# Causal masking of the layer-0 attention probabilities moved to GpSimd after the exponential, with the slot-row scatters interleaved into the same Pool loop

A Trainium2 kernel in raw Bass, reviewed for correctness before it was run.

## The reference

~~~python
import numpy as np
import jax
import jax.numpy as jnp
def _softmax(x, axis=-1):
    return jax.nn.softmax(x, axis=axis)
def _gelu(x):
    return jax.nn.gelu(x, approximate=True)
def _silu(x):
    return jax.nn.silu(x)
def _sigmoid(x):
    return jax.nn.sigmoid(x)
def _layernorm(x, axis=-1, eps=1e-05):
    m = jnp.mean(x, axis=axis, keepdims=True)
    v = jnp.var(x, axis=axis, keepdims=True)
    return (x - m) / jnp.sqrt(v + eps)
def _scatter_add(tgt, idx, src, axis=0):
    return tgt.at[idx].add(src)
def _segment_sum(src, seg, n):
    return jax.ops.segment_sum(src, seg, n)
kernel_name = 'mk_recurrent_d2_jaxref_r8_dc5f8d'
def setup_inputs(seed: int=0):
    np.random.seed(seed)
    _w = jnp.asarray
    def _L0_attn_setup():
        import jax, jax.numpy as jnp
        import numpy as np
        D_MODEL = 128
        NUM_HEADS = 16
        D_K = D_MODEL // NUM_HEADS
        BATCH, SEQ = (2, 256)
        key = jax.random.key(seed)
        k = jax.random.split(key, 5)
        std = np.sqrt(2.0 / (D_MODEL + D_MODEL)).astype(np.float32)
        return {'x': jax.random.normal(k[0], (BATCH, SEQ, D_MODEL), dtype=jnp.float32), 'WQ': jax.random.normal(k[1], (D_MODEL, D_MODEL), dtype=jnp.float32) * std, 'WK': jax.random.normal(k[2], (D_MODEL, D_MODEL), dtype=jnp.float32) * std, 'WV': jax.random.normal(k[3], (D_MODEL, D_MODEL), dtype=jnp.float32) * std, 'WO': jax.random.normal(k[4], (D_MODEL, D_MODEL), dtype=jnp.float32) * std}
    _L0_attn_in = _L0_attn_setup()
    def _L0_ffn_setup():
        import jax, jax.numpy as jnp
        import numpy as np
        W_SCALE = 0.02
        TOP_K = 2
        key = jax.random.key(seed)
        ks = jax.random.split(key, 5)
        B, S, H, I, E = (2, 128, 128, 512, 8)
        return {'x': jax.random.normal(ks[0], (B, S, H), dtype=jnp.float32), 'gate': jax.random.normal(ks[1], (H, E), dtype=jnp.float32) * W_SCALE, 'experts_w1': jax.random.normal(ks[2], (E, H, I), dtype=jnp.float32) * W_SCALE, 'experts_w2': jax.random.normal(ks[3], (E, I, H), dtype=jnp.float32) * W_SCALE, 'experts_w3': jax.random.normal(ks[4], (E, H, I), dtype=jnp.float32) * W_SCALE}
    _L0_ffn_in = _L0_ffn_setup()
    def _L1_attn_setup():
        import jax, jax.numpy as jnp
        import numpy as np
        import math
        LN_EPS = 1e-05
        def _layernorm(h, gamma, beta):
            mu = jnp.mean(h, axis=-1, keepdims=True)
            var = jnp.var(h, axis=-1, keepdims=True)
            return (h - mu) * jax.lax.rsqrt(var + LN_EPS) * gamma + beta
        key = jax.random.key(seed)
        ks = jax.random.split(key, 6)
        B, S, D = (4, 512, 128)
        x = jax.random.normal(ks[0], (B, S, D), dtype=jnp.float32)
        W_omega = jax.random.normal(ks[1], (D, D), dtype=jnp.float32) / math.sqrt(D)
        b_omega = jnp.zeros((D,), dtype=jnp.float32)
        log_scale = jnp.full((D,), math.log(0.1), dtype=jnp.float32)
        ln_gamma = jnp.ones((4 * D,), dtype=jnp.float32)
        ln_beta = jnp.zeros((4 * D,), dtype=jnp.float32)
        W1 = jax.random.normal(ks[2], (2 * D, 4 * D), dtype=jnp.float32) / math.sqrt(4 * D)
        b1 = jnp.zeros((2 * D,), dtype=jnp.float32)
        W2 = jax.random.normal(ks[3], (D, 2 * D), dtype=jnp.float32) / math.sqrt(2 * D)
        b2 = jnp.zeros((D,), dtype=jnp.float32)
        return {'x': x, 'W_omega': W_omega, 'b_omega': b_omega, 'log_scale': log_scale, 'ln_gamma': ln_gamma, 'ln_beta': ln_beta, 'W1': W1, 'b1': b1, 'W2': W2, 'b2': b2}
    _L1_attn_in = _L1_attn_setup()
    def _L1_ffn_setup():
        import jax, jax.numpy as jnp
        import numpy as np
        B, L, M = (4, 256, 128)
        G, E = (8, 8)
        CAP_FACTOR = 2.0
        def _ffn_size(m, widening=8.0):
            f = int(widening * m) * 2 // 3
            return f + (8 - f) % 8
        H = _ffn_size(M)
        def _gating_top2(logits, C):
            Gd, Sd, Ed = logits.shape
            raw = jax.nn.softmax(logits, axis=-1)
            idx1 = jnp.argmax(raw, axis=-1)
            m1 = jax.nn.one_hot(idx1, Ed, dtype=logits.dtype)
            gate1 = jnp.sum(raw * m1, axis=-1)
            rest = raw * (1.0 - m1)
            idx2 = jnp.argmax(rest, axis=-1)
            m2 = jax.nn.one_hot(idx2, Ed, dtype=logits.dtype)
            gate2 = jnp.sum(rest * m2, axis=-1)
            p1 = jnp.cumsum(m1, axis=-2) - m1
            m1 = m1 * (p1 < C).astype(m1.dtype)
            p1 = jnp.sum(p1 * m1, axis=-1)
            m1_flat = jnp.sum(m1, axis=-1)
            m1_count = jnp.sum(m1, axis=-2)
            p2 = jnp.cumsum(m2, axis=-2) - m2 + m1_count[:, None, :]
            m2 = m2 * (p2 < C).astype(m2.dtype)
            p2 = jnp.sum(p2 * m2, axis=-1)
            m2_flat = jnp.sum(m2, axis=-1)
            gate1 = gate1 * m1_flat
            gate2 = gate2 * m2_flat
            c1 = (gate1[..., None] * jax.nn.one_hot(idx1, Ed, dtype=jnp.float32))[..., None] * jax.nn.one_hot(p1.astype(jnp.int32), C, dtype=jnp.float32)[:, :, None, :]
            c2 = (gate2[..., None] * jax.nn.one_hot(idx2, Ed, dtype=jnp.float32))[..., None] * jax.nn.one_hot(p2.astype(jnp.int32), C, dtype=jnp.float32)[:, :, None, :]
            combine = (c1 + c2).astype(logits.dtype)
            dispatch = (combine != 0).astype(logits.dtype)
            return (dispatch, combine)
        key = jax.random.key(seed)
        k0, k1, k2, k3, k4 = jax.random.split(key, 5)
        return {'inputs': jax.random.normal(k0, (B, L, M), jnp.float32), 'router_w': jax.random.normal(k1, (M, E), jnp.float32) * 0.02, 'w0_kernel': jax.random.normal(k2, (E, M, H), jnp.float32) * 0.02, 'w1_kernel': jax.random.normal(k3, (E, M, H), jnp.float32) * 0.02, 'wo_kernel': jax.random.normal(k4, (E, H, M), jnp.float32) * 0.02}
    _L1_ffn_in = _L1_ffn_setup()
    _d = {'L0_attn_x': _L0_attn_in['x'], 'L0_attn_WQ': _L0_attn_in['WQ'], 'L0_attn_WK': _L0_attn_in['WK'], 'L0_attn_WV': _L0_attn_in['WV'], 'L0_attn_WO': _L0_attn_in['WO'], 'L0_ffn_gate': _L0_ffn_in['gate'], 'L0_ffn_experts_w1': _L0_ffn_in['experts_w1'], 'L0_ffn_experts_w2': _L0_ffn_in['experts_w2'], 'L0_ffn_experts_w3': _L0_ffn_in['experts_w3'], 'L1_attn_W_omega': _L1_attn_in['W_omega'], 'L1_attn_b_omega': _L1_attn_in['b_omega'], 'L1_attn_log_scale': _L1_attn_in['log_scale'], 'L1_attn_ln_gamma': _L1_attn_in['ln_gamma'], 'L1_attn_ln_beta': _L1_attn_in['ln_beta'], 'L1_attn_W1': _L1_attn_in['W1'], 'L1_attn_b1': _L1_attn_in['b1'], 'L1_attn_W2': _L1_attn_in['W2'], 'L1_attn_b2': _L1_attn_in['b2'], 'L1_ffn_router_w': _L1_ffn_in['router_w'], 'L1_ffn_w0_kernel': _L1_ffn_in['w0_kernel'], 'L1_ffn_w1_kernel': _L1_ffn_in['w1_kernel'], 'L1_ffn_wo_kernel': _L1_ffn_in['wo_kernel']}
    _x0 = _d['L0_attn_x']
    _d['L0_attn_x'] = jax.random.normal(jax.random.fold_in(jax.random.key(seed), 1), (2, 1024, 128), dtype=_x0.dtype)
    del _x0
    return _d
def reference(L0_attn_x, L0_attn_WQ, L0_attn_WK, L0_attn_WV, L0_attn_WO, L0_ffn_gate, L0_ffn_experts_w1, L0_ffn_experts_w2, L0_ffn_experts_w3, L1_attn_W_omega, L1_attn_b_omega, L1_attn_log_scale, L1_attn_ln_gamma, L1_attn_ln_beta, L1_attn_W1, L1_attn_b1, L1_attn_W2, L1_attn_b2, L1_ffn_router_w, L1_ffn_w0_kernel, L1_ffn_w1_kernel, L1_ffn_wo_kernel):
    def _L0_attn_ref(x, WQ, WK, WV, WO):
        import jax, jax.numpy as jnp
        import numpy as np
        D_MODEL = 128
        NUM_HEADS = 16
        D_K = D_MODEL // NUM_HEADS
        BATCH, SEQ = (2, 256)
        B, S, E = x.shape
        mask = jnp.where(jnp.triu(jnp.ones((S, S), dtype=bool), k=1), -jnp.inf, 0.0).astype(x.dtype)
        def heads(W):
            return (x @ W).reshape(B, S, NUM_HEADS, D_K).transpose(0, 2, 1, 3)
        Q, K, V = (heads(WQ), heads(WK), heads(WV))
        score = jnp.einsum('bhqd,bhkd->bhqk', Q, K) / jnp.sqrt(jnp.asarray(D_K, x.dtype))
        score = score + mask
        score = score - jnp.max(score, axis=-1, keepdims=True)
        score = jnp.exp(score)
        score = score / jnp.sum(score, axis=-1, keepdims=True)
        out = jnp.einsum('bhqk,bhkd->bhqd', score, V)
        out = out.transpose(0, 2, 1, 3).reshape(B, S, E)
        return out @ WO
    def _L0_ffn_ref(x, gate, experts_w1, experts_w2, experts_w3):
        import jax, jax.numpy as jnp
        import numpy as np
        W_SCALE = 0.02
        TOP_K = 2
        E = experts_w1.shape[0]
        router_logits = jnp.einsum('bsh,he->bse', x, gate)
        routing_weights, selected = jax.lax.top_k(router_logits, TOP_K)
        routing_weights = jax.nn.softmax(routing_weights, axis=-1)
        onehot = jax.nn.one_hot(selected, E, dtype=x.dtype)
        tok_w = jnp.einsum('bsk,bske->bse', routing_weights, onehot)
        g = jnp.einsum('bsh,ehi->ebsi', x, experts_w1)
        u = jnp.einsum('bsh,ehi->ebsi', x, experts_w3)
        hid = jax.nn.silu(g) * u
        eo = jnp.einsum('ebsi,eih->ebsh', hid, experts_w2)
        out = jnp.einsum('ebsh,bse->bsh', eo, tok_w)
        return out
    def _L1_attn_ref(x, W_omega, b_omega, log_scale, ln_gamma, ln_beta, W1, b1, W2, b2):
        import jax, jax.numpy as jnp
        import numpy as np
        import math
        LN_EPS = 1e-05
        def _layernorm(h, gamma, beta):
            mu = jnp.mean(h, axis=-1, keepdims=True)
            var = jnp.var(h, axis=-1, keepdims=True)
            return (h - mu) * jax.lax.rsqrt(var + LN_EPS) * gamma + beta
        B, S, D = x.shape
        omega = jnp.einsum('bsd,ed->bse', x, W_omega) + b_omega
        position = jnp.arange(1, S + 1, dtype=x.dtype).reshape(1, S, 1)
        pos_scale = 1.0 / jnp.sqrt(position)
        omega_scaled = omega * jnp.exp(log_scale) * pos_scale
        phi = jnp.cumsum(omega_scaled, axis=1)
        cos_phi = jnp.cos(phi)
        sin_phi = jnp.sin(phi)
        cm_real = x * cos_phi
        cm_imag = x * sin_phi
        mem_real = jnp.cumsum(cm_real, axis=1) / position
        mem_imag = jnp.cumsum(cm_imag, axis=1) / position
        ret_real = mem_real * cos_phi + mem_imag * sin_phi
        ret_imag = mem_imag * cos_phi - mem_real * sin_phi
        context = jnp.concatenate([cm_real, cm_imag, ret_real, ret_imag], axis=-1)
        h = _layernorm(context, ln_gamma, ln_beta)
        h = jnp.einsum('bsd,ed->bse', h, W1) + b1
        h = jax.nn.gelu(h, approximate=False)
        h = jnp.einsum('bsd,ed->bse', h, W2) + b2
        return x + h
    def _L1_ffn_ref(inputs, router_w, w0_kernel, w1_kernel, wo_kernel):
        import jax, jax.numpy as jnp
        import numpy as np
        B, L, M = (4, 256, 128)
        G, E = (8, 8)
        CAP_FACTOR = 2.0
        def _ffn_size(m, widening=8.0):
            f = int(widening * m) * 2 // 3
            return f + (8 - f) % 8
        H = _ffn_size(M)
        def _gating_top2(logits, C):
            Gd, Sd, Ed = logits.shape
            raw = jax.nn.softmax(logits, axis=-1)
            idx1 = jnp.argmax(raw, axis=-1)
            m1 = jax.nn.one_hot(idx1, Ed, dtype=logits.dtype)
            gate1 = jnp.sum(raw * m1, axis=-1)
            rest = raw * (1.0 - m1)
            idx2 = jnp.argmax(rest, axis=-1)
            m2 = jax.nn.one_hot(idx2, Ed, dtype=logits.dtype)
            gate2 = jnp.sum(rest * m2, axis=-1)
            p1 = jnp.cumsum(m1, axis=-2) - m1
            m1 = m1 * (p1 < C).astype(m1.dtype)
            p1 = jnp.sum(p1 * m1, axis=-1)
            m1_flat = jnp.sum(m1, axis=-1)
            m1_count = jnp.sum(m1, axis=-2)
            p2 = jnp.cumsum(m2, axis=-2) - m2 + m1_count[:, None, :]
            m2 = m2 * (p2 < C).astype(m2.dtype)
            p2 = jnp.sum(p2 * m2, axis=-1)
            m2_flat = jnp.sum(m2, axis=-1)
            gate1 = gate1 * m1_flat
            gate2 = gate2 * m2_flat
            c1 = (gate1[..., None] * jax.nn.one_hot(idx1, Ed, dtype=jnp.float32))[..., None] * jax.nn.one_hot(p1.astype(jnp.int32), C, dtype=jnp.float32)[:, :, None, :]
            c2 = (gate2[..., None] * jax.nn.one_hot(idx2, Ed, dtype=jnp.float32))[..., None] * jax.nn.one_hot(p2.astype(jnp.int32), C, dtype=jnp.float32)[:, :, None, :]
            combine = (c1 + c2).astype(logits.dtype)
            dispatch = (combine != 0).astype(logits.dtype)
            return (dispatch, combine)
        Bb, Ll, Mm = inputs.shape
        S = Bb * Ll // G
        x = inputs.reshape(G, S, Mm)
        logits = jnp.einsum('GSM,ME->GSE', x, router_w)
        cap = int(CAP_FACTOR * S / E)
        C = (cap + 3) // 4 * 4
        dispatch, combine = _gating_top2(logits, C)
        expert_inputs = jnp.einsum('GSEC,GSM->EGCM', dispatch, x)
        layer_w0 = jnp.einsum('EGCM,EMH->EGCH', expert_inputs, w0_kernel)
        layer_w1 = jnp.einsum('EGCM,EMH->EGCH', expert_inputs, w1_kernel)
        hidden = jax.nn.gelu(layer_w0, approximate=True) * layer_w1
        expert_outputs = jnp.einsum('EGCH,EHM->EGCM', hidden, wo_kernel)
        out = jnp.einsum('EGCM,GSEC->GSM', expert_outputs, combine)
        return out.reshape(Bb, Ll, Mm)
    x = L0_attn_x
    xn = _layernorm(x, axis=-1)
    s = _L0_attn_ref(xn, L0_attn_WQ, L0_attn_WK, L0_attn_WV, L0_attn_WO)
    g = _silu(_L0_ffn_ref(xn, L0_ffn_gate, L0_ffn_experts_w1, L0_ffn_experts_w2, L0_ffn_experts_w3))
    x = x + s * g
    xn = _layernorm(x, axis=-1)
    s = _L1_attn_ref(xn, L1_attn_W_omega, L1_attn_b_omega, L1_attn_log_scale, L1_attn_ln_gamma, L1_attn_ln_beta, L1_attn_W1, L1_attn_b1, L1_attn_W2, L1_attn_b2)
    g = _silu(_L1_ffn_ref(xn, L1_ffn_router_w, L1_ffn_w0_kernel, L1_ffn_w1_kernel, L1_ffn_wo_kernel))
    x = x + s * g
    return x
_drawn_inputs = setup_inputs
def setup_inputs(seed=0):
    import zlib
    import numpy as np
    out = dict(_drawn_inputs(seed))
    spreads = {'L1_attn_b_omega': (0.0, 0.8),
     'L1_attn_log_scale': (-2.3025851249694824, 0.6),
     'L1_attn_ln_gamma': (1.0, 0.6),
     'L1_attn_ln_beta': (0.0, 0.8),
     'L1_attn_b1': (0.0, 0.8),
     'L1_attn_b2': (0.0, 0.8)}
    factors = {'L0_attn_WQ': 8.0,
     'L0_attn_WK': 8.0,
     'L0_attn_WV': 8.0,
     'L0_attn_WO': 8.0,
     'L0_ffn_gate': 8.0,
     'L0_ffn_experts_w1': 8.0,
     'L0_ffn_experts_w2': 8.0,
     'L0_ffn_experts_w3': 8.0,
     'L1_attn_W_omega': 8.0,
     'L1_attn_W1': 8.0,
     'L1_attn_W2': 8.0,
     'L1_ffn_router_w': 8.0,
     'L1_ffn_w0_kernel': 8.0,
     'L1_ffn_w1_kernel': 8.0,
     'L1_ffn_wo_kernel': 8.0}
    for name, (base, spread) in spreads.items():
        noise = np.random.default_rng([zlib.crc32(name.encode()), seed]).standard_normal(out[name].shape)
        drawn = base * np.exp(spread * noise) if base else spread * noise
        out[name] = jnp.asarray(drawn.astype(out[name].dtype))
    for name, factor in factors.items():
        out[name] = (out[name] * factor).astype(out[name].dtype)
    return out
~~~

## The kernel before

This version passed the check below.

Parts that the change does not touch are left out, as marked.

~~~python
from contextlib import ExitStack
import numpy as np
import concourse.bass as bass
from concourse import mybir
ALU = mybir.AluOpType
ACT = mybir.ActivationFunctionType
F32 = mybir.dt.float32
BF16 = mybir.dt.bfloat16
I32 = mybir.dt.int32
I16 = mybir.dt.int16
AX_X = mybir.AxisListType.X
P = 128
B, S, D = 2, 1024, 128
T = B * S
NT = T // P
H, DK = 16, 8
HG = 4
NG = B * (H // HG)
QT = S // P
E = 8
I0 = 512
NB0 = 2 * T // P + E
XB0, YB0 = 8, 4
assert NB0 % XB0 == 0 and XB0 % YB0 == 0
KR = 9 * DK
# ... lines 26 to 28 left out
HT = 6
HS = [(115 * min(k, 4) + 114 * max(k - 4, 0), 115 if k < 4 else 114) for k in range(HT)]
ROW = D + 2
BIG = 3.0e38
EPS = 1e-5
W_META, ID_META = D, D + 1
SCALE = float(DK) ** -0.5
C_ID, C_UP, C_LT, C_SEL, C_K128, C_BLK, C_SLOT, C_DUMP = 0, 128, 256, 384, 392, 408, 448, 576
C_GRP = 608
C_W = 624
TWO_PI = 2.0 * float(np.pi)
# ... lines 40 to 42 left out
ROUND = 12582912.0
PI_DOWN = 3.1415925
HALF_PI = float(np.float32(np.pi / 2))
# ... lines 46 to 51 left out
STAGES = [(half, kt) for half in range(2) for kt in range(QT // 2 * half + QT // 2)]
NS = len(STAGES)
# ... lines 54 to 67 left out
EXP_UNITS = exp_units(NS)
TALL = 96
CHOICE_STEPS = 13
POSITION_STEPS = 22
SPREAD_BANK = (1, 3, 0, 2)
SCATTER_AT = 4 * EXP_UNITS + 4
FIRST_TILES, LATER_TILES = (7, 4, 5, 2), (0, 6, 3, 1)
FIRST_PAIRS = 23
# ... lines 76 to 82 left out
def routing_step(k, pair):
# ... lines 84 to 90 left out
    return [("position",)] if CHOICE_STEPS + 2 <= turn < CHOICE_STEPS + 2 + POSITION_STEPS else []
def step_plan(k):
    if k < 0:
        return opening_plan()
# ... lines 95 to 128 left out
def build(nc, x, WQ, WK, WV, WO, gate, w1, w2, w3, WomT, b_om, log_scale, gamma, beta, W1T, b1, W2T, b2,
# ... lines 130 to 132 left out
    qscr = nc.dram_tensor("q_parts", (P, 3, T), BF16, kind="Internal").ap()
    kscr = nc.dram_tensor("k_parts", (P, 3, 3, T), BF16, kind="Internal").ap()
    xs0 = nc.dram_tensor("slots0", (NB0 * P, ROW), F32, kind="Internal").ap()
    dest1 = nc.dram_tensor("dest1", (SLOTS1 + 2 * T, 1), I32, kind="Internal").ap()
    ys = [nc.dram_tensor("results0", (2 * T + NB0 * P, D), F32, kind="Internal").ap(),
          nc.dram_tensor("results1", (2 * T + SLOTS1, D), F32, kind="Internal").ap()]
    with ExitStack() as ctx:
        def sb(name, shape, dt=F32):
            return ctx.enter_context(nc.sbuf_tensor(name, shape, dt))
        def sem(name):
            return ctx.enter_context(nc.semaphore(name))
        C = sb("C", [P, C_W])
# ... lines 145 to 166 left out
        AW, MW = 101 * 256, 66 * 256
        arena = sb("arena", [P, AW + MW])
        def region(at, words, dt=F32):
            a = arena[:, at:at + words]
            return a if dt is F32 else a.bitcast(dt)
        QK = region(0, 12288, BF16).rearrange("p (s j o t) -> p s j o t", s=3, j=HG, o=2)
# ... lines 173 to 178 left out
        V = region(20480, NT * H * 9).rearrange("p (n h d) -> p n h d", n=NT, h=H)
        OT = region(22784, 1024)
        mrow = region(23808, 1024, BF16).rearrange("p (s t) -> p s t", s=2)
        MP = region(24832, 1024, BF16).rearrange("p (s m c) -> p s m c", s=2, m=32)
# ... lines 183 to 211 left out
        W2T_sb = region(13440, 256).rearrange("p (c o) -> p c o", c=2)
        b2_sb = region(13696, 128)
        ew = [[region(13824 + s * 2144 + w * H1, H1) for w in range(2)] +
              [region(13824 + s * 2144 + 2 * H1, HT * D).rearrange("p (k d) -> p k d", k=HT)] for s in range(2)]
        hT1 = region(18112, 2 * HT * 512).rearrange("p (s k c) -> p s k c", s=2, k=HT)
        act1 = region(24256, 1024).rearrange("p (s c) -> p s c", s=2)
        assert 24256 + 1024 <= AW
        XT1 = region(6144, E * 512).rearrange("p (e g c) -> p e g c", e=E, g=G1)
        yb1 = region(0, 4 * 512).rearrange("p (s m d) -> p s m d", s=4, m=4)
        oh = region(18112, 8 * 512).rearrange("p (n c) -> p n c", n=8)
        iota = region(25280, 512)
        dest = region(25792, E * 4, I32)
        sums = shared[:, 0:1024].rearrange("p (a t) -> p a t", a=2)
        vecs = sb("vecs", [P, 16])
        ctxT = region(A2, 8192).rearrange("p (c t) -> p c t", c=4)
        tmpA = region(A2 + 8192, 2048)
        tmpB = region(A2 + 10240, 2048)
        cosT = region(A2 + 12288, 2048)
        sinT = region(A2 + 14336, 2048)
        h1g = region(A2 + 8192, 4096).rearrange("p (o t) -> p o t", o=2)
        banks = ctx.enter_context(nc.psum_tensor("banks", [P, 8, 512], F32))
        psE = banks[:, 0:4, :].rearrange("p (s a) c -> p s (a c)", s=2)
        psM = banks[:, 4:6, :]
        psO = banks[:, 6:8, :].rearrange("p a c -> p (a c)")
        ring_e = [banks[:, i, :] for i in range(3)]
        ring_m = [banks[:, 3 + i, :] for i in range(4)]
        O = banks[:, 7, :]
        names = """sum_ps sum_sb ld_const bc_done zeros_in tall_set half_ready sqrt0_in sqrt0_out ld_spread stacked_done sel_ps sel_a sel_d ld_proj ld_moe0 ld_posr ld_L1 pads_in pads1_in xn_ready xT_ps xT_sb proj_ps
            p1_done rem_done v_ps v_sb ld_gate lg_ps lg_sb selb_ready pre_ps pre_sb routed
            m_ready m_free e_ready e_free pv_done o_evac turned mp_ready mrow_ready mrow_in
            aT_ps aT_sb s_ps s_done rows_ready scattered blkpos_ready a_ps a_sb g_ps u_ps
            sg_done hid_done ht_ps ht_done y_ps y_done f_done gated ew_free om_ps om_done
            phi_ready abs_ready trig_done ctx_ready sq_done st_ps wprep cb_ps rb_diag rb_ps
            rb_sb h1_ps h1_pre h1_act h2_ps s1_done out_done dve_chain route_op gates_exp gates_d v_ones
            r_done p2_done mem_set zero_o x2_done wg_ps wg_done el_done sqrt_in sqrt_out
            y1_done disp_ps disp_sb oh_ready dest_in sin_done u1_ps g1_ps hid1_done act1_done gate_zero lt_ps lt_sb"""
        Z = {n: sem(n) for n in names.split()}
        ld_x = [sem(f"ld_x{i}") for i in range(2)]
        qk_store = [sem(f"qk_store{i}") for i in range(B)]
        slot_in = [sem(f"slot_in{i}") for i in range(3)]
        xb_in = [sem(f"xb_in{i}") for i in range(XB0)]
        yb_out = [sem(f"yb_out{i}") for i in range(YB0)]
        ld_y = [sem(f"ld_y_{i}") for i in range(2)]
        ld_y1 = [sem(f"ld_y1_{i}") for i in range(2)]
        w_in = [sem(f"w_in{i}") for i in range(2)]
        wo_in = [sem(f"wo_in{i}") for i in range(2)]
        y1_out = [sem(f"y1_out{i}") for i in range(4)]
        block = ctx.enter_context(nc.Block())
        def chain(eng, name):
            count = [0]
            def link(ins):
                count[0] += 1
                ins.then_inc(Z[name], 1)
                eng.wait_ge(Z[name], count[0])
            return link
# ... lines 267 to 271 left out
        def _(sp):
            for b in range(B):
                sp.dma_start(x_in[:, QT * b:QT * b + QT, :], x_t[:, QT * b:QT * b + QT, :]).then_inc(ld_x[b], 16)
            sp.dma_start(C[:, :], consts).then_inc(Z["ld_const"], 16)
            sp.dma_start(idt[:, :], ids[:, 0:2 * NT]).then_inc(Z["ld_const"], 16)
            sp.dma_start(wqkv[:, 0, :], WQ).then_inc(Z["ld_proj"], 16)
            sp.dma_start(wqkv[:, 1, :], WK).then_inc(Z["ld_proj"], 16)
            sp.dma_start(wqkv[:, 2, :], WV).then_inc(Z["ld_proj"], 16)
            sp.dma_start(wo_sb, WO).then_inc(Z["ld_proj"], 16)
            sp.dma_start(region(23808, HG * KR, I16)[0:3 * HG * DK, :], spread_rows[0:3 * HG * DK, :]).then_inc(Z["ld_spread"], 16)
            sp.wait_ge(Z["gate_zero"], 1)
            sp.dma_start(gate_sb[:, 0, 0:E], gate).then_inc(Z["ld_gate"], 16)
# ... lines 284 to 290 left out
            def load_group(g):
# ... lines 292 to 295 left out
                if g >= 3:
                    sp.wait_ge(Z["e_ready"], EXP_UNITS * (g - 2))
                sp.dma_start(QK[0:KR, slot, :, 1, :],
                             bass.AP(kscr.tensor, HG * hq * KR * T + b * S,
                                     [[T, KR], [KR * T, HG], [1, S]])).then_inc(slot_in[slot], 16)
                for j in range(HG):
                    sp.dma_start(QK[0:KR, slot, j, 0, :],
                                 bass.AP(qscr.tensor, (HG * hq + j) * DK * 3 * T + b * S,
                                         [[T, 3 * DK], [0, 3], [1, S]])).then_inc(slot_in[slot], 16)
            def load_block(c, j):
                sp.dma_start(xb0[:, c, :], xs0[bass.ds(j * P, P), :]).then_inc(xb_in[c], 16)
            store_parts(0)
            load_group(1)
            store_parts(1)
            zero_rows = region(0, 12288, I16).rearrange("p (s m t) -> p s m t", s=3, t=S)
            for s in range(3):
                sp.dma_start(zero_rows[KR:TALL, s, :, :],
                             bass.AP(spread_rows.tensor, 3 * HG * DK * 2 * HG * KR, [[0, TALL - KR], [0, 2 * HG], [1, S]])).then_inc(Z["zeros_in"], 16)
            for g in range(NG):
                sp.wait_ge(Z["mrow_ready"], 2 * (g + 1))
                if g == 0:
                    sp.wait_ge(Z["tall_set"], 6)
                for j in range(HG):
                    sp.dma_start(QK[TALL:TALL + 3, g % 3, j, 0, :], mrow[32 * j:32 * j + 3, g % 2, :]).then_inc(Z["mrow_in"], 16)
                if 2 <= g + 2 < NG:
                    load_group(g + 2)
                if g == 0:
                    sp.dma_start(xs0, pad_rows).then_inc(Z["pads_in"], 16)
                elif g == 1:
                    sp.dma_start(w1_sb.rearrange("p (e i) -> p e i", e=E), w1.rearrange("e h i -> h e i")).then_inc(Z["ld_moe0"], 16)
                elif g == 2:
                    sp.dma_start(w3_sb.rearrange("p (e i) -> p e i", e=E), w3.rearrange("e h i -> h e i")).then_inc(Z["ld_moe0"], 16)
                elif g == 3:
                    sp.dma_start(w2_sb.rearrange("p (e k h) -> p e k h", e=E, k=4),
                                 w2.rearrange("e (k p) h -> p e k h", p=P)).then_inc(Z["ld_moe0"], 16)
                elif g == 4:
                    sp.dma_start(dest1[0:SLOTS1, :].rearrange("(p j) o -> p (j o)", p=P), ids[:, 2 * NT:4 * NT]).then_inc(Z["pads1_in"], 16)
                elif g == 5:
                    sp.dma_start(ys[1][0:2 * T, :], pad_rows[0:2 * T, 0:D]).then_inc(Z["pads1_in"], 16)
                elif g == 7:
                    sp.wait_ge(Z["scattered"], 16 * 2 * NT)
                    for c in range(XB0):
                        load_block(c, c)
            sp.wait_ge(Z["pv_done"], NG * NS)
            sp.dma_start(x1, x_t).then_inc(Z["ld_posr"], 16)
            sp.dma_start(pscale, bass.AP(pos_rows.tensor, 0, [[0, P], [1, S]])).then_inc(Z["ld_L1"], 16)
            sp.dma_start(rpos, bass.AP(pos_rows.tensor, S, [[0, P], [1, S]])).then_inc(Z["ld_L1"], 16)
            sp.dma_start(iota, bass.AP(pos_rows.tensor, 2 * S, [[0, P], [1, 512]])).then_inc(Z["ld_L1"], 16)
            sp.dma_start(WomT_sb, WomT).then_inc(Z["ld_L1"], 16)
            sp.dma_start(W1g, W1T.rearrange("(c p) o -> p c o", p=P)).then_inc(Z["ld_L1"], 16)
            sp.dma_start(W2T_sb, W2T.rearrange("(c p) o -> p c o", p=P)).then_inc(Z["ld_L1"], 16)
            sp.dma_start(b2_sb, bass.AP(b2.tensor, 0, [[0, P], [1, D]])).then_inc(Z["ld_L1"], 16)
            sp.dma_start(vecs[:, 0:1], b_om.rearrange("(p o) -> p o", o=1)).then_inc(Z["ld_L1"], 16)
            sp.dma_start(vecs[:, 1:2], log_scale.rearrange("(p o) -> p o", o=1)).then_inc(Z["ld_L1"], 16)
            sp.dma_start(vecs[:, 2:6], gamma.rearrange("(c p) -> p c", p=P), allow_slow_non_contiguous=True).then_inc(Z["ld_L1"], 16)
            sp.dma_start(vecs[:, 6:10], beta.rearrange("(c p) -> p c", p=P), allow_slow_non_contiguous=True).then_inc(Z["ld_L1"], 16)
            sp.dma_start(vecs[:, 10:12], b1.rearrange("(c p) -> p c", p=P), allow_slow_non_contiguous=True).then_inc(Z["ld_L1"], 16)
            with sp.Fori(0, NB0 // XB0 - 1) as i:
                for c in range(XB0):
# ... lines 355 to 367 left out
                    sp.dma_start(ew[s][w], k[e, :, :]).then_inc(w_in[s], 16)
                if e >= 2:
                    sp.wait_ge(Z["ew_free"], e - 1)
                sp.dma_start(ew[s][2][0:115, 0:4, :],
                             wok[e, 0:460, :].rearrange("(k p) m -> p k m", p=115)).then_inc(wo_in[s], 16)
                sp.dma_start(ew[s][2][0:114, 4:6, :],
                             wok[e, 460:H1, :].rearrange("(k p) m -> p k m", p=114)).then_inc(wo_in[s], 16)
            for e in range(E):
                load_expert(e)
                if e == 3:
                    sp.wait_ge(Z["scattered"], 16 * 4 * NT)
                    sp.dma_start(dest, dest1[0:SLOTS1, :].rearrange("(p j) o -> p (j o)", p=P)).then_inc(Z["dest_in"], 16)
            for s in range(4):
                sp.wait_ge(y1_out[s], 64 * (E // 4))
            for c in range(2):
                tiles = slice(8 * c, 8 * c + 8)
                sp.dma_start(ya[:, tiles, :], ys[1][c * S:(c + 1) * S, :].rearrange("(n p) d -> p n d", p=P)).then_inc(ld_y1[c], 16)
                sp.dma_start(yb[:, tiles, :], ys[1][T + c * S:T + (c + 1) * S, :].rearrange("(n p) d -> p n d", p=P)).then_inc(ld_y1[c], 16)
            for c in range(4):
                sp.wait_ge(Z["x2_done"], c + 1)
                sp.dma_start(out_t[:, 4 * c:4 * c + 4, :], x1[:, 4 * c:4 * c + 4, :]).then_inc(Z["out_done"], 16)
            sp.wait_ge(Z["out_done"], 64)
        @block.gpsimd
        def _(pool):
            pool.memset(V, 1.0).then_inc(Z["v_ones"], 1)
            pool.memset(mpart[:, :, :], -BIG).then_inc(Z["mem_set"], 1)
            pool.memset(MP, 0.0).then_inc(Z["mem_set"], 1)
            def scatter_rows():
                for a in range(2):
                    for n in range(NT):
                        pool.wait_ge(Z["e_ready"], SCATTER_AT + 4 * (NT * a + n))
                        pool.indirect_dma_start(xs0, bass.IndirectOffsetOnAxis(ap=posn[:, a, n:n + 1], axis=0),
                                                rows[a][:, n, :], None).then_inc(Z["scattered"], 16)
            def scatter_destinations():
                for a in range(2):
                    pool.wait_ge(Z["routed"], 2 + a)
                    for n in range(NT):
                        if NT * a + n >= 4:
                            pool.wait_ge(Z["hid1_done"], (2 * (NT * a + n) - 4) // 3)
                        pool.indirect_dma_start(dest1, bass.IndirectOffsetOnAxis(ap=posn[:, a, n:n + 1], axis=0),
                                                idt[:, NT * a + n:NT * a + n + 1], None).then_inc(Z["scattered"], 16)
            pool.wait_ge(Z["mem_set"], 2)
            pool.wait_ge(Z["sel_ps"], 4 * HG)
            for s in range(3):
                if s:
                    pool.wait_ge(Z["tall_set"], 2 * s)
                pool.memset(QK[TALL:P, s, :, 1, :], 1.0).then_inc(Z["tall_set"], 1)
                pool.wait_ge(Z["tall_set"], 2 * s + 1)
                pool.memset(QK[TALL:P, s, :, 0, :], 0.0).then_inc(Z["tall_set"], 1)
            pool.wait_ge(Z["pads_in"], 16)
            pool.wait_ge(Z["routed"], 1)
            pool.wait_ge(Z["rows_ready"], 1)
            scatter_rows()
            def scatter_results(c, j):
                pool.wait_ge(Z["y_done"], j + 1)
                pool.nop(nofuse=True)
                pool.indirect_dma_start(ys[0], bass.IndirectOffsetOnAxis(ap=yb0[:, c, ID_META:ROW].bitcast(I32), axis=0),
                                        yb0[:, c, 0:D], None).then_inc(yb_out[c], 16)
            with pool.Fori(0, NB0 // YB0) as i:
                for c in range(YB0):
                    scatter_results(c, YB0 * i + c)
            pool.wait_ge(Z["pads1_in"], 32)
            scatter_destinations()
            pool.wait_ge(Z["dest_in"], 16)
            for e in range(E):
                pool.wait_ge(Z["y1_done"], e + 1)
                for m in range(4):
                    pool.indirect_dma_start(
                        ys[1], bass.IndirectOffsetOnAxis(ap=dest[:, 4 * e + m:4 * e + m + 1], axis=0),
                        yb1[:, e % 4, m, :], None).then_inc(y1_out[e % 4], 16)
        @block.scalar
        def _(act):
            def sqrt_of(times):
                act.wait_ge(Z["sqrt_in"], times)
                act.activation(rstd[:, 1, :], rstd[:, 0, :], ACT.Sqrt).then_inc(Z["sqrt_out"], 1)
            for b in range(B):
                act.wait_ge(Z["sqrt0_in"], b + 1)
                act.activation(rstd[:, 1, QT * b:QT * b + QT], rstd[:, 0, QT * b:QT * b + QT], ACT.Sqrt).then_inc(Z["sqrt0_out"], 1)
            act.wait_ge(Z["v_ones"], 1)
            def spread_out(copy, u):
                w, half, j = u // 2 % 2, u % 2, u // 4
                act.wait_ge(Z["sel_ps"], u + 1)
                return copy(QK[0:KR, 0, j, w, 512 * half:512 * half + 512], banks[0:KR, SPREAD_BANK[u % 4], :])
            def across_copy(c):
                act.wait_ge(Z["xT_ps"], c + 1)
                act.copy(xnT[:, 512 * c:512 * c + 512], psM[:, 0, :]).then_inc(Z["xT_sb"], 1)
            across_copy(0)
            for c in range(4):
                cols = slice(512 * c, 512 * c + 512)
                for v in (2 * c, 2 * c + 1):
                    part = (parts_q, parts_k)[v % 2]
                    act.wait_ge(Z["proj_ps"], v + 1)
                    act.copy(part[:, 0, cols], psE[:, v % 2, 0:512]).then_inc(Z["p1_done"], 1)
                if c < 3:
# ... lines 462 to 469 left out
            for u in range(0, 4 * HG, 2):
                spread_out(act.copy, u).then_inc(Z["sel_a"], 1)
            act.wait_ge(Z["xn_ready"], 1)
            act.copy(rows[1][:, :, 0:D], xn).then_inc(Z["rows_ready"], 1)
            act.wait_ge(qk_store[0], 64)
            act.wait_ge(qk_store[1], 64)
            e = 0
            for k in range(NG + 1):
                for step in step_plan(k):
                    if step[0] == "exp":
                        _, stage, heads = step
                        half, kt = STAGES[stage]
                        r, n = NS * k + stage, 512 - max(0, P * kt - 512 * half)
                        act.wait_ge(Z["e_ready"], e + 1)
                        if r >= 4:
                            act.wait_ge(Z["pv_done"], r - 3)
                        act.activation(Pr[:, r % 4, heads[0]:heads[-1] + 1, 0:n],
                                       ring_e[e % 3][:, 0:len(heads) * n].rearrange("p (j c) -> p j c", j=len(heads)), ACT.Exp,
                                       scale=SCALE).then_inc(Z["e_free"], 1)
                        e += 1
                    elif step[0] == "counts":
                        act.wait_ge(Z["gates_d"], 1)
                        act.activation(rs[:, 3, :], rs[:, 2, :], ACT.Exp).then_inc(Z["gates_exp"], 1)
                    elif step[0] == "evac":
                        _, g, half = step
                        act.wait_ge(Z["pv_done"], NS * g + (NS if half else QT // 2))
                        if g >= 1:
                            act.wait_ge(Z["turned"], 2 * (g - 1) + half + 1)
# ... lines 498 to 537 left out
            gate_half(0, 1)
            act.wait_ge(Z["ld_L1"], 16 * 12)
            act.activation(vecs[:, 12:13], vecs[:, 1:2], ACT.Exp).then_inc(Z["el_done"], 1)
            sqrt_of(1)
            for c in range(4):
                act.wait_ge(Z["xT_ps"], 5 + c)
                act.copy(xnT[:, 512 * c:512 * c + 512], psM[:, c % 2, :]).then_inc(Z["xT_sb"], 1)
            act.wait_ge(Z["lt_ps"], 1)
            act.copy(act1[:, 0, :], psE[:, 0, 0:512]).then_inc(Z["lt_sb"], 1)
# ... lines 547 to 557 left out
            for e in range(E):
                for k in range(HT):
# ... lines 560 to 575 left out
                    elif (e, k) == (7, 1):
                        act.wait_ge(Z["sum_ps"], 1)
                        act.copy(sums[:, 0, :], psO[:, 0:512]).then_inc(Z["sum_sb"], 1)
            act.wait_ge(Z["sum_ps"], 2)
            act.copy(sums[:, 1, :], psO[:, 512:1024]).then_inc(Z["sum_sb"], 1)
            sqrt_of(2)
# ... lines 582 to 593 left out
        def _(dve):
# ... lines 595 to 627 left out
            R = [rt[:, i, :, :] for i in range(11)]
# ... lines 629 to 1076 left out
        def _(pe):
            def across(n, dst):
                return pe.transpose(dst, xn[:, n, :], ident)
            pe.wait_ge(Z["ld_const"], 32)
            pe.wait_ge(Z["ld_proj"], 64)
            pe.wait_ge(Z["half_ready"], 1)
            def across_chunk(c):
                if c == 2:
                    pe.wait_ge(Z["xn_ready"], 1)
                for n in range(4):
                    ins = across(4 * c + n, psM[:, 0, P * n:P * n + P])
                ins.then_inc(Z["xT_ps"], 1)
            across_chunk(0)
            for c in range(4):
                cols = slice(512 * c, 512 * c + 512)
                pe.wait_ge(Z["xT_sb"], c + 1)
                for v in (2 * c, 2 * c + 1):
                    if v >= 2:
                        pe.wait_ge(Z["r_done"], v - 1)
                    pe.matmul(psE[:, v % 2, 0:512], wqkv[:, v % 2, :], xnT[:, cols], start=True, stop=True).then_inc(Z["proj_ps"], 1)
                if c < 3:
                    across_chunk(c + 1)
# ... lines 1099 to 1108 left out
            def counts(l, n, ps):
                pe.wait_ge(Z["selb_ready"], l + 1)
                chosen = sel_b[:, 0:n // 128, :, :].rearrange("p a n e -> p (a n e)")
                pe.matmul(ps[:, 0:n], before_b, chosen, start=True, stop=True)
                pe.matmul(ps[:, 256:256 + n], ones_b, chosen, start=True, stop=True).then_inc(Z["pre_ps"], 1)
            pe.wait_ge(Z["ld_spread"], 16)
            pe.wait_ge(Z["stacked_done"], 1)
            for u in range(4 * HG):
                w, half, j = u // 2 % 2, u % 2, u // 4
                if 2 <= u < 4:
                    pe.wait_ge(Z["r_done"], 5 + u)
                elif u >= 4:
                    pe.wait_ge(Z["sel_d" if u % 2 else "sel_a"], u // 2 - 1)
                pe.matmul(banks[0:KR, SPREAD_BANK[u % 4], :], spread_w[0:3 * HG * DK, w, j, :],
                          stacked[0:3 * HG * DK, w, 512 * half:512 * half + 512], start=True, stop=True).then_inc(Z["sel_ps"], 1)
            pe.wait_ge(Z["v_sb"], 4)
            pe.wait_ge(Z["rem_done"], 8)
            pe.wait_ge(Z["bc_done"], 1)
            pe.wait_ge(Z["mem_set"], 2)
            pe.wait_ge(Z["sel_a"], 2 * HG)
            pe.wait_ge(Z["sel_d"], 2 * HG)
            unit = 0
            e = 0
            loaded = -1
            def unit_free():
                if unit >= 4:
                    pe.wait_ge(Z["m_free"], unit - 3)
                return ring_m[unit % 4]
            for k in range(-1, NG + 1):
                rows_p1 = KR if k < 0 else TALL
                if k == 0:
                    pe.wait_ge(Z["zeros_in"], 48)
                    pe.wait_ge(Z["tall_set"], 6)
                if 0 <= k < NG:
                    pe.wait_ge(Z["mrow_in"], 64 * (k + 1))
                for step in step_plan(k):
                    if step[0] == "exp":
                        _, stage, heads = step
                        half, kt = STAGES[stage]
                        q, slot = max(P * kt, 512 * half), k % 3
                        n = 512 * half + 512 - q
                        if e >= 3:
                            pe.wait_ge(Z["e_free"], e - 2)
                        for at, j in enumerate(heads):
                            ins = pe.matmul(ring_e[e % 3][:, at * n:at * n + n], QK[:, slot, j, 1, P * kt:P * kt + P],
                                            QK[:, slot, j, 0, q:q + n], start=True, stop=kt // 4 != half)
                            if kt // 4 == half:
                                ins = pe.matmul(ring_e[e % 3][:, at * n:at * n + P], upper_b, ident_b, start=False, stop=True)
                        ins.then_inc(Z["e_ready"], 1)
                        e += 1
                    elif step[0] == "p1":
                        _, g, heads, i, half = step
                        slot = g % 3
                        if g > loaded:
                            if g > 0:
                                pe.wait_ge(slot_in[slot], 16 * (HG + 1) * (g // 3 + (slot > 0)))
                            loaded = g
                        n = min(512, (i + 1) * P - 512 * half)
                        ps = unit_free()
                        for at, j in enumerate(heads):
                            ins = pe.matmul(ps[:, at * n:at * n + n], QK[0:rows_p1, slot, j, 0, P * i:P * i + P],
                                            QK[0:rows_p1, slot, j, 1, 512 * half:512 * half + n], start=True, stop=len(heads) == 1)
                            if len(heads) > 1:
                                ins = pe.matmul(ps[:, at * n + n - P:at * n + n], ident_b, upper_b, start=False, stop=True)
                        ins.then_inc(Z["m_ready"], 1)
                        unit += 1
                    elif step[0] == "logits":
                        pe.wait_ge(Z["ld_gate"], 32)
                        logits(O)
                    elif step[0] == "counts":
                        ps = unit_free()
                        counts(0, 128, ps)
                        pe.wait_ge(Z["pre_ps"], 1)
                        pe.sem_inc(Z["m_ready"], 1)
                        unit += 1
                    elif step[0] == "maxrow":
                        _, g, half = step
                        pe.wait_ge(Z["mp_ready"], g + 1)
                        ps = unit_free()
                        for i in range(4):
                            for j in range(HG):
                                ins = pe.matmul(ps[32 * j:32 * j + 32, P * i:P * i + P],
                                                MP[:, g % 2, j * QT + 4 * half + i, :], ident_b, start=True, stop=True)
                        ins.then_inc(Z["m_ready"], 1)
                        unit += 1
                    elif step[0] == "pv":
                        _, g, stage = step
                        half, kt = STAGES[stage]
                        b, hq = divmod(g, H // HG)
                        q, r = max(P * kt - 512 * half, 0), NS * g + stage
                        pe.wait_ge(Z["e_free"], EXP_UNITS * g + exp_units(stage + 1))
                        if kt == 0 and r > 0:
                            pe.wait_ge(Z["o_evac"], 2 * g + half)
                        elif kt == 0:
                            pe.wait_ge(Z["zero_o"], 1)
                        for j in range(HG):
                            ins = pe.matmul(O[32 * j:32 * j + DK + 1, q:512], V[:, QT * b + kt, HG * hq + j, :],
                                            Pr[:, r % 4, j, 0:512 - q], start=(kt == 0), stop=(kt == 4 * half + 3))
                        ins.then_inc(Z["pv_done"], 1)
                    elif step[0] == "turn":
                        _, g, half = step
                        pe.wait_ge(Z["o_evac"], 2 * g + half + 1)
                        ps = unit_free()
                        for n in range(4):
                            q = P * (4 * half + n)
                            ins = pe.transpose(ps[:, P * n:P * n + P], OT[:, q:q + P], ident)
                        ins.then_inc(Z["turned"], 1)
                        pe.wait_ge(Z["turned"], 2 * g + half + 1)
                        pe.sem_inc(Z["m_ready"], 1)
                        unit += 1
            pe.wait_ge(Z["m_free"], unit)
            def turn_in(c, j, uses):
                pe.wait_ge(xb_in[c % XB0], 16 * uses)
                if not isinstance(j, int) or j >= 1:
                    pe.wait_ge(Z["a_sb"], j)
                pe.transpose(psO[:, 0:P], xb0[:, c % XB0, 0:D], ident).then_inc(Z["a_ps"], 1)
            expert = [pe.alloc_register(f"expert{c}") for c in range(4)]
            def read_expert(c, j):
                pe.reg_load(expert[c % 4], blk_e[0:1, bass.ds(j, 1)])
            def up(c, j, last=False):
                e = pe.snap(expert[c % 4], min_val=0, max_val=E - 1)
                pe.wait_ge(Z["a_sb"], j + 1)
                if not isinstance(j, int) or j >= 2:
                    pe.wait_ge(Z["sg_done"], j - 1)
                pe.matmul(psE[:, c % 2, 0:512], xT0[:, c % 2, :], w1_sb[:, bass.ds(e * 512, 512)], start=True, stop=True).then_inc(Z["g_ps"], 1)
                if not isinstance(j, int) or j >= 2:
                    pe.wait_ge(Z["hid_done"], j - 1)
                pe.matmul(psE[:, c % 2, 512:1024], xT0[:, c % 2, :], w3_sb[:, bass.ds(e * 512, 512)], start=True, stop=True).then_inc(Z["u_ps"], 1)
                if not last:
                    read_expert(c + 1, j + 1)
# ... lines 1239 to 1245 left out
            def down(c, j):
# ... lines 1247 to 1253 left out
                ins.then_inc(Z["y_ps"], 1)
            pe.wait_ge(Z["ld_moe0"], 48)
            pe.wait_ge(Z["blkpos_ready"], 1)
            read_expert(0, 0)
# ... lines 1258 to 1287 left out
            for c in range(4):
# ... lines 1289 to 1294 left out
                ins.then_inc(Z["s_ps"], 1)
            pe.wait_ge(Z["ld_L1"], 16 * 12)
            pe.wait_ge(Z["y_done"], NB0)
            for o in range(2):
# ... lines 1299 to 1301 left out
            pe.wait_ge(Z["s_done"], 4)
            pe.wait_ge(Z["xn_ready"], 2)
            for c in range(4):
                if c >= 2:
                    pe.wait_ge(Z["xT_sb"], 4 + c - 1)
                for n in range(4):
                    ins = across(4 * c + n, psM[:, c % 2, P * n:P * n + P])
                ins.then_inc(Z["xT_ps"], 1)
            for c in range(4):
                pe.wait_ge(Z["xT_sb"], 5 + c)
                ins = pe.matmul(psE[32 * c:32 * c + 32, 0, 0:512], gate_sb[:, 1, :], xnT[:, 512 * c:512 * c + 512],
                                start=True, stop=True)
# ... lines 1314 to 1318 left out
            counts(1, 256, psM[:, 1, :])
            pe.wait_ge(Z["ld_L1"], 16 * 12)
            for c in range(4):
                pe.matmul(psE[:, c // 2, 512 * (c % 2):512 * (c % 2) + 512], WomT_sb, xnT[:, 512 * c:512 * c + 512],
                          start=True, stop=True).then_inc(Z["om_ps"], 1)
            pe.wait_ge(Z["wprep"], 1)
            for c in range(4):
# ... lines 1326 to 1336 left out
            def up1(s, e, k, uses):
# ... lines 1338 to 1342 left out
                if not isinstance(e, int) or HT * e + k >= 2:
                    pe.wait_ge(Z["act1_done"], HT * e + k - 1)
                pe.matmul(psE[0:hn, k % 2, 0:512], ew[s][0][:, h0:h0 + hn], XT1[:, e, :, :], start=True, stop=True).then_inc(Z["g1_ps"], 1)
                if not isinstance(e, int) or HT * e + k >= 2:
                    pe.wait_ge(Z["hid1_done"], HT * e + k - 1)
                pe.matmul(psE[0:hn, k % 2, 512:1024], ew[s][1][:, h0:h0 + hn], XT1[:, e, :, :], start=True, stop=True).then_inc(Z["u1_ps"], 1)
            def down1(s, e):
                pe.wait_ge(wo_in[s], 32 * (e // 2 + 1))
# ... lines 1351 to 1414 left out
_INS = ["L0_attn_x", "L0_attn_WQ", "L0_attn_WK", "L0_attn_WV", "L0_attn_WO", "L0_ffn_gate", "L0_ffn_experts_w1",
# ... lines 1416 to 1418 left out
_TURNED = {"L1_attn_W_omega", "L1_attn_W1", "L1_attn_W2"}
# ... lines 1420 to 1449 left out
def kernel(**inputs):
# ... lines 1451 to 1456 left out
    def give(name, a):
        a = _np.ascontiguousarray(a)
        arrays[f"in_{name}_dram"] = a
        args[name] = nc.dram_tensor(f"in_{name}_dram", a.shape, _mybir.dt.from_np(a.dtype), kind="ExternalInput").ap()
# ... lines 1461 to 1465 left out
    out = nc.dram_tensor("out_0_dram", (B, S, D), _mybir.dt.float32, kind="ExternalOutput").ap()
# ... lines 1467 to 1472 left out
~~~

## The change

The change takes the causal mask out of the TensorE score pass: the extra `upper_b`/`ident_b` matmul on each diagonal block is dropped. After ScalarE has exponentiated a diagonal stage, GpSimd zeroes the entries whose key lies after the query with one `affine_select` over the four heads. A new semaphore `causal` hands the cut stage to the PV matmuls. The 32 scatters of routed rows are woven into the same Pool loop, one every three exp units, so that Pool serves both jobs in the order of `step_plan`.

~~~diff
--- before.py
+++ after.py
@@ -235,9 +235,9 @@
         psO = banks[:, 6:8, :].rearrange("p a c -> p (a c)")
         ring_e = [banks[:, i, :] for i in range(3)]
         ring_m = [banks[:, 3 + i, :] for i in range(4)]
         O = banks[:, 7, :]
-        names = """sum_ps sum_sb ld_const bc_done zeros_in tall_set half_ready sqrt0_in sqrt0_out ld_spread stacked_done sel_ps sel_a sel_d ld_proj ld_moe0 ld_posr ld_L1 pads_in pads1_in xn_ready xT_ps xT_sb proj_ps
+        names = """sum_ps sum_sb ld_const bc_done zeros_in tall_set causal half_ready sqrt0_in sqrt0_out ld_spread stacked_done sel_ps sel_a sel_d ld_proj ld_moe0 ld_posr ld_L1 pads_in pads1_in xn_ready xT_ps xT_sb proj_ps
             p1_done rem_done v_ps v_sb ld_gate lg_ps lg_sb selb_ready pre_ps pre_sb routed
             m_ready m_free e_ready e_free pv_done o_evac turned mp_ready mrow_ready mrow_in
             aT_ps aT_sb s_ps s_done rows_ready scattered blkpos_ready a_ps a_sb g_ps u_ps
             sg_done hid_done ht_ps ht_done y_ps y_done f_done gated ew_free om_ps om_done
@@ -391,14 +391,22 @@
         def _(pool):
             pool.memset(V, 1.0).then_inc(Z["v_ones"], 1)
             pool.memset(mpart[:, :, :], -BIG).then_inc(Z["mem_set"], 1)
             pool.memset(MP, 0.0).then_inc(Z["mem_set"], 1)
-            def scatter_rows():
-                for a in range(2):
-                    for n in range(NT):
-                        pool.wait_ge(Z["e_ready"], SCATTER_AT + 4 * (NT * a + n))
-                        pool.indirect_dma_start(xs0, bass.IndirectOffsetOnAxis(ap=posn[:, a, n:n + 1], axis=0),
-                                                rows[a][:, n, :], None).then_inc(Z["scattered"], 16)
+            def scatter_row(n):
+                a, t = divmod(n, NT)
+                if n == 0:
+                    pool.wait_ge(Z["pads_in"], 16)
+                    pool.wait_ge(Z["routed"], 1)
+                    pool.wait_ge(Z["rows_ready"], 1)
+                pool.indirect_dma_start(xs0, bass.IndirectOffsetOnAxis(ap=posn[:, a, t:t + 1], axis=0),
+                                        rows[a][:, t, :], None).then_inc(Z["scattered"], 16)
+            def cut_stage(k, stage):
+                half, kt = STAGES[stage]
+                r = NS * k + stage
+                pool.wait_ge(Z["e_free"], EXP_UNITS * k + exp_units(stage + 1))
+                pool.affine_select(Pr[:, r % 4, :, 0:P], Pr[:, r % 4, :, 0:P], [[0, HG], [1, P]], ALU.is_ge, 0.0,
+                                   base=0, channel_multiplier=-1).then_inc(Z["causal"], 1)
             def scatter_destinations():
                 for a in range(2):
                     pool.wait_ge(Z["routed"], 2 + a)
                     for n in range(NT):
@@ -413,12 +421,21 @@
                     pool.wait_ge(Z["tall_set"], 2 * s)
                 pool.memset(QK[TALL:P, s, :, 1, :], 1.0).then_inc(Z["tall_set"], 1)
                 pool.wait_ge(Z["tall_set"], 2 * s + 1)
                 pool.memset(QK[TALL:P, s, :, 0, :], 0.0).then_inc(Z["tall_set"], 1)
-            pool.wait_ge(Z["pads_in"], 16)
-            pool.wait_ge(Z["routed"], 1)
-            pool.wait_ge(Z["rows_ready"], 1)
-            scatter_rows()
+            e = 0
+            for k in range(NG):
+                for step in step_plan(k):
+                    if step[0] == "exp":
+                        _, stage, heads = step
+                        half, kt = STAGES[stage]
+                        e += 1
+                        if heads[-1] == HG - 1 and kt // 4 == half:
+                            cut_stage(k, stage)
+                        if e >= SCATTER_AT and (e - SCATTER_AT) % 3 == 0 and (e - SCATTER_AT) // 3 < 2 * NT:
+                            pool.wait_ge(Z["e_ready"], e)
+                            scatter_row((e - SCATTER_AT) // 3)
+            assert (e - SCATTER_AT) // 3 >= 2 * NT - 1
             def scatter_results(c, j):
                 pool.wait_ge(Z["y_done"], j + 1)
                 pool.nop(nofuse=True)
                 pool.indirect_dma_start(ys[0], bass.IndirectOffsetOnAxis(ap=yb0[:, c, ID_META:ROW].bitcast(I32), axis=0),
@@ -1150,11 +1167,9 @@
                         if e >= 3:
                             pe.wait_ge(Z["e_free"], e - 2)
                         for at, j in enumerate(heads):
                             ins = pe.matmul(ring_e[e % 3][:, at * n:at * n + n], QK[:, slot, j, 1, P * kt:P * kt + P],
-                                            QK[:, slot, j, 0, q:q + n], start=True, stop=kt // 4 != half)
-                            if kt // 4 == half:
-                                ins = pe.matmul(ring_e[e % 3][:, at * n:at * n + P], upper_b, ident_b, start=False, stop=True)
+                                            QK[:, slot, j, 0, q:q + n], start=True, stop=True)
                         ins.then_inc(Z["e_ready"], 1)
                         e += 1
                     elif step[0] == "p1":
                         _, g, heads, i, half = step
@@ -1195,9 +1210,12 @@
                         _, g, stage = step
                         half, kt = STAGES[stage]
                         b, hq = divmod(g, H // HG)
                         q, r = max(P * kt - 512 * half, 0), NS * g + stage
-                        pe.wait_ge(Z["e_free"], EXP_UNITS * g + exp_units(stage + 1))
+                        if kt // 4 == half:
+                            pe.wait_ge(Z["causal"], QT * g + kt + 1)
+                        else:
+                            pe.wait_ge(Z["e_free"], EXP_UNITS * g + exp_units(stage + 1))
                         if kt == 0 and r > 0:
                             pe.wait_ge(Z["o_evac"], 2 * g + half)
                         elif kt == 0:
                             pe.wait_ge(Z["zero_o"], 1)
~~~

## The check

The check is the build for the chip, then a run in the instruction-level simulator with its race detector on. The run must end, and the outputs must be finite and agree with the reference within bounds. The ways it can end:

A. it passes
B. a data race: two accesses to the same memory (SBUF, PSUM or DRAM) that nothing orders, a PSUM bank conflict among them
C. a semaphore race: a wait that different increments can meet, or an increment or clear that is not ordered with a wait and can change what the wait sees
D. deadlock or hang: instructions wait on each other for ever, whether the build finds the cycle, the simulator stops, or the run times out
E. NaN or inf turns up in an output or on the way
F. wrong values: finite, but they differ from the reference by more than the check allows
G. a read of memory that was never written or still holds another tile's data, or an access out of bounds
H. the build refuses the kernel: no space, an operand or instruction that the hardware rules do not allow, or a check of the builder such as low-precision accumulation
I. the chip stops the program with an error

## The review, before the run

**Numerics of the unmasked exponential (least trusted).** ScalarE still runs `ACT.Exp` with `scale=SCALE` on the whole score tile. The running max reaches the scores through the `mrow` rows of `QK`. That max must be causal: p1 still adds `upper_b` on its multi-head diagonal tiles. The old score pass also pushed future keys far down before the exp; the new one does not.

A future key's argument is therefore SCALE·(s_future − max_causal), which nothing bounds above by 0.
- WQ and WK have std 0.088·8 ≈ 0.71. Over 128 layer-normed inputs, Q and K have std about 8.
- A dot product over 8 dims has std 64·√8 ≈ 181, or about 64 after SCALE.
- Query 0 has only its own score as max, and 127 future keys in its block. The differences have std near 90, over 32 batch-head pairs and many early rows.
- fp32 exp overflows above about 88.7, so `Pr` receives +inf in many places.

`affine_select` then selects 0.0 rather than multiplying, so PV itself would see clean data. The inf nevertheless exists as an ACT result and as a Pool input. A simulator that demands finite values on the way stops at the first diagonal exp. Only one that looks at outputs alone lets it through.

**Mask geometry: safe.** The pattern `[[0, HG], [1, P]]` with `channel_multiplier=-1` gives c − p, kept where ≥ 0. Partition p is key P·kt+p and column c is query P·kt+c, because q = P·kt on diagonal stages. Every diagonal n is at least 128, so columns 0:P of all four heads are written before the read.

**`causal` counts: safe.** Half 0 has diagonal kt 0..3 and half 1 has kt 4..7. That is 8 = QT increments per group, in kt order. PE waits `QT * g + kt + 1`, which matches. Pool is the only incrementer.

**`Pr` slots: safe.**
- ACT write to Pool: `e_free ≥ EXP_UNITS*k + exp_units(stage+1)`.
- Pool to PE: `causal`, attached to the select. Columns beyond P, which Pool does not touch, are ordered transitively through the same chain.
- PE to the next ACT write of slot r%4: `pv_done ≥ r-3`, so the earlier cut has also finished.

**Score PSUM banks: safe.** Each head writes its own columns with `start=True, stop=True`, and nothing accumulates. Clearing bits for the bank harms no open group. Reuse is still guarded by `e_free ≥ e-2`.

**Scatter schedule.** The stage sizes give 11 + 27 = 38 units per group, hence 304 in all, and `SCATTER_AT` is 156. The last scatter falls at 156 + 3·31 = 249, and (304−156)//3 = 49 ≥ 31, so the assertion holds. There are 32 increments of 16, which meets SP's wait of `16*2*NT`. SP issues the group-7 `mrow_in` loads before that wait, so no cycle arises there.

**Deadlock.** Pool now blocks inside the loop at unit 156, in group 4 after its first cut, on `pads_in`, `routed` and `rows_ready`.
- `pads_in` comes from SP at g = 0, and `rows_ready` from ACT before the attention loop.
- `routed` is safe if DVE's position steps end before PE needs a later group-4 cut.
- Logits use bank `O` before the first PV, and 13 + 2 + 22 = 37 routing turns follow. They should end well before group 4, but the hidden lines of `routing_step` leave a small doubt.
- Elsewhere Pool cuts in exp order, and PV follows the same order.

**Scatter races.** `posn` and `rows` are covered once by `routed` and `rows_ready` at n = 0, and Pool's program order carries that on. `xs0` follows `pads_in`.

**Build rules.** Pool touches only SBUF here. The in-place select has matching shapes and plain operands.

Chances: A 0.25, B 0.03, C 0.01, D 0.06, E 0.59, F 0.02, G 0.01, H 0.02, I 0.01.

Forecast: E

## The result

The version produced NaN or inf.

~~~text
NonfiniteError: dt.float32@banks_set:[[4096, 128], [1, 512]]_acted has 49 nonfinite elements, 0.07476806640625%
~~~

## Why

The exponential now sees scores of future keys with nothing to hold them down. Before the change, each diagonal unit of the score pass added a second matmul, `ins = pe.matmul(ring_e[e % 3][:, at * n:at * n + P], upper_b, ident_b, start=False, stop=True)`. It laid the causal mask on the PSUM scores before ScalarE read them. The change deletes it and leaves `QK[:, slot, j, 0, q:q + n], start=True, stop=True)`.

ScalarE still runs `ACT.Exp` with `scale=SCALE` over the whole tile. `affine_select` cuts only afterwards, on `Pr`, because it waits for `e_free`, which the Exp itself increments.

The row maximum is folded into the scores through the `mrow` rows of `QK`. For the first query tile (`i = 0`, `n = 128`, several heads in a unit) p1 still adds `upper_b`, so that maximum covers only keys up to the query. Key and query positions that are allowed then have an argument of at most about 0. A future key has SCALE·(s_future − max), which can be positive and large.

The input scale makes it large:
- WQ and WK have std √(2/256)·8 ≈ 0.71, so Q and K entries have std about 8.
- A score over 8 dimensions has std about 181, and about 64 after SCALE.
- For query 0 the maximum is its own score, so the differences to 127 future keys have std near 90. fp32 exp overflows above about 88.7.

The message fits. A `banks` pattern of 128 partitions by 512 columns is one whole PSUM bank, 65,536 elements, and 49 of them is the printed 0.07476806640625%. A `kt = 0`, `half = 0` unit reads such a bank with one head and n = 512. Its diagonal block holds 8,128 future pairs. The early queries, whose maxima cover few keys, can supply a few dozen overflows. Later diagonal blocks have maxima over at least 129 keys and should overflow rarely. The suffix `_acted` agrees with an activation result, so the run stopped before the select could clean that unit.

No repair is shown. The smallest one is to put back the deleted lines in PE's "exp" step: `start=True, stop=kt // 4 != half)` and the `if kt // 4 == half:` matmul with `upper_b`, `ident_b` (not run). This bounds the argument before the exponential, so it removes the cause. The Pool cut then only rewrites entries the mask should already have sent to zero. It can be dropped together with `causal`, provided that PV's wait on `e_free` is put back for the diagonal stages. The interleaved scatters, the `causal` waits and the `Pr` slot order have nothing to do with the message.

Taking the maximum over future keys as well would not be a sound substitute. For the very pairs that overflow now, an allowed key would instead sink towards underflow, down to a row sum of zero in the worst case (not run).

The evidence does not settle which group, head or unit tripped, nor whether the 49 elements are all +inf. It also does not show whether the rest of the change, Pool's waits and scatters included, would have passed.

## On a chip

By the code, the overflowing entries all lie in the triangle that `affine_select` replaces with 0.0, so if the select discards them the PV sums would be clean and mainly the checker objects. The Trainium skill's "ScalarE: Activation LUTs" says out-of-range inputs are handled per range, but neither it nor the code states what a large finite argument of exp returns or how the select treats an infinity. Harm on a chip is therefore neither shown nor ruled out.

## The review in hindsight

The forecast was right. The step that decided it was "A future key's argument is therefore SCALE·(s_future − max_causal), which nothing bounds above by 0.", followed by real numbers from the `factors` table: std 64 after SCALE against a limit near 88.7. The review also kept apart the value stored by the select and the value produced by ScalarE, which is why it did not let the later cut close the suspicion.

Two small points were looser than the rest. "The first diagonal exp" is more exact than the message allows, since it names a bank-wide operand and no unit. The causal maximum was checked only for the "multi-head diagonal tiles" of p1. The single-head ones (`i = 2` and `i = 3` with `half = 0`, `i = 6` and `i = 7` with `half = 1`; their n of 384 or 512 leaves no room for a second head in the bank) get no `upper_b` there, and how they are masked is in lines left out. The argument stands without them, because the early rows, where overflow is likeliest, belong to the multi-head tile `i = 0`.

## What to carry to other kernels

When a mask moves from before an exponential to after it, ask what the exponential computes on the masked entries, not only whether they are removed later. If the subtracted maximum covers only the allowed entries, it puts no bound on the others; work out the spread of the scores from the input scales and compare it with the overflow limit, starting with the rows whose maximum covers fewest keys. A checker that tests an activation's result stops at the intermediate infinity, even where a later select would discard it.
